# A change to a kernel

A Trainium2 kernel in raw Bass. Each change is traced through the code before it is run; then its result is given, and at the end why.

## The inputs

The reference program's inputs, by name, type and shape:

~~~text
L0_attn_x: float32 [4, 4096, 512]
L0_attn_w_in: float32 [1024, 512]
L0_attn_b_in: float32 [1024]
L0_attn_w_dt: float32 [512, 512]
L0_attn_b_dt: float32 [512]
L0_attn_A_log: float32 [512, 16]
L0_attn_w_B: float32 [16, 512]
L0_attn_b_B: float32 [16]
L0_attn_w_C: float32 [16, 512]
L0_attn_b_C: float32 [16]
L0_attn_D: float32 [512]
L0_attn_w_out: float32 [512, 512]
L0_attn_b_out: float32 [512]
L0_attn_gamma: float32 [512]
L0_attn_beta: float32 [512]
L0_ffn_Win: float32 [512, 64]
L0_ffn_bin_: float32 [64]
L0_ffn_W1: float32 [64, 16]
L0_ffn_b1: float32 [64, 16]
L0_ffn_W2: float32 [64, 16]
L0_ffn_b2: float32 [64]
L0_ffn_Wout: float32 [64, 512]
L0_ffn_bout: float32 [512]
L0_c: float32 [4, 512]
L0_wmod: float32 [512, 3072]
~~~

## The kernel

This version passes the check below. Parts that the changes do not touch are left out, as marked.

~~~python
def build_program(nc, ap, B, L, D, N, M, INNER):
    import concourse.bass as bass
    from concourse import mybir
    from contextlib import ExitStack
    f32 = mybir.dt.float32
    f32r = mybir.dt.float32r
    ALU = mybir.AluOpType
    ACT = mybir.ActivationFunctionType
    T = 128
    P = 128
    KD = D // P
    NB = L // T
    U = 64
    SU = T // U
    UNITS = KD * SU
    G = T // 32
    HN = N // 2
    J = INNER // 2
    EPS = 1e-5
    ctx = ExitStack()
    with ctx:
        def sb(name, shape, dt=f32):
            return ctx.enter_context(nc.sbuf_tensor(name, shape, dt))
        def pb(name, shape):
            return ctx.enter_context(nc.psum_tensor(name, shape, f32))
        def sem(name):
            return ctx.enter_context(nc.semaphore(name))
# ... lines 28 to 64 left out
        dt_t = sb("dt_t", [P, 2, KD, T])
        u_hi = sb("u_hi", [P, D], f32r)
        u_lo = sb("u_lo", [P, D], f32r)
        u_st = sb("u_st", [P, G, D], f32r)
        cb_t = sb("cb_t", [2 * N, T])
        c_st = sb("c_st", [2 * 32, T], f32r)
        b_st = sb("b_st", [P, G, N], f32r)
        b_dg = sb("b_dg", [P, 2, G, N, 32], f32r)
        c_bc = sb("c_bc", [P, 2, N, T])
        decay = sb("decay", [P, KD, SU, N, U])
        dec0 = sb("dec0", [P, 2, SU, N])
        carry = sb("carry", [P, N])
        hs = sb("hs", [P, 4, N, U])
# ... lines 78 to 81 left out
        h2_t = sb("h2_t", [P, KD, T])
        rel = sb("rel", [P, J, T])
        t1 = rel[:, 0:D // T, :].rearrange("p a b -> p (a b)")
        gm = sb("gm", [P, T])
        c_tmp = gm[:, 0:KD * B].rearrange("p (k b) -> p k b", k=KD)
        norm = sb("norm", [P, 3, 10])
        st, mv, lv, rstd = ([norm[:, n, a:z] for n in range(3)] for a, z in ((0, 6), (6, 8), (8, 9), (9, 10)))
        eps = sb("eps", [P, 1])
        idle = sb("idle", [P, 1])
        work = decay[:, :, :, :, :].rearrange("p a b c d -> p (a b c d)")
        wm4 = work[:, 0:KD * 4 * D].rearrange("p (k n) -> p k n", k=KD)
        wmg = work[:, 0:KD * 2 * D].rearrange("p (k n) -> p k n", k=KD)
        row = lambda n: work[:, (2 * KD + n) * D:(2 * KD + n + 1) * D]
        gamma_b, beta_b, wout_b, bout_b, sign, gate_a, gate_b = (row(n) for n in range(7))
        c_rep = row(7).rearrange("p (k n) -> p k n", k=KD)
        b_out = x_res[0:1, 0, :]
        bout_g = sign[64:65]
        b_ps = pb("b_ps", [P, 2, N * U])
        dn = [pb(f"dense{n}", [P, 512]) for n in range(3)]
        pre_ps = dn[2]
        c_bank = [dn[n] for n in (0, 0, 1, 0)]
        small = pb("small", [P, T])
        y_ps = s_ps = small[:, :]
        cb_ps = small[0:2 * N, :]
        bst_ps = small[:, 0:G * N]
        Q = 16
        N_WEIGHTS = 4 + 5 * 2 + 6
        once = """w_loaded b2_loaded wm_loaded wmg_loaded rows_loaded const_zeroed const_masks sel_copied
        neg_done scal_done c_exp c_one c_rcp silu_c mods_ps mods_done c_rep_done gates_ps sign_done gate_done
        bhi_split batch_ready""".split()
        per_block = {
            "SP": dict(ust_loaded=4 * G * Q),
            "Pool": dict(u_done=1, xres_done=1, prod_done=UNITS, tg_done=1, x1_done=1),
            "PE": dict(xt_ps=1, xs_ps=1, v_ps=1, u_ps=1, z_ps=1, cb_made=1, bst_made=1, cbc_ps=4,
                       b_ps_done=UNITS, y_ps_done=KD, ust_free=1, res_ps=1, pre_made=1, x2t_ps=1, s_made=1, g_made=1, out_ps=1),
            "ACT": dict(lv0_done=1, lv1_done=1, lv2_done=1, rstd0_done=1, rstd1_done=1, rstd2_done=1,
                        h_done=KD, ab_done=1, ev_done=1, lnv_done=1, uhi_done=1, ez_done=1, lz_done=1,
                        sig_done=1, cb_done=1, cbc_done=4, dec_done=2 * KD, h2_done=KD, rel_done=J),
            "DVE": dict(st0_done=1, st1_done=1, st2_done=1, mv0_done=1, mv1_done=1, mv2_done=1, xn_done=1,
                        xs_done=1, v_done=1, dt_done=1, ulo_done=1, z_done=1, sz_done=1, chi_done=1,
                        clo_done=1, brep_done=1, bhi_done=1, blo_done=2, bdg_done=1, dec0_done=KD,
                        dec_zeroed=KD, carry_done=UNITS, b_fixed=UNITS, scan_done=UNITS, state_saved=KD,
                        pair_done=KD, yx_done=KD, yz_done=KD, t1_done=1, xn2_done=1, gm_done=1, out_done=1),
        }
        S = {n: sem(n) for n in once + [n for names in per_block.values() for n in names]}
        x_loaded = [sem("x_loaded_even"), sem("x_loaded_odd")]
        stored = [sem("stored_even"), sem("stored_odd")]
        FIRST = 4
        def count_up(eng, name):
            for n, v in per_block[name].items():
                eng.sem_inc(S[n], FIRST * v)
        def x_count(k, p):
            return k * (Q // 2) + (Q - p * (Q // 2))
        def batches(eng, start, part):
            with eng.Fori(0, B) as batch:
                start(batch)
                k = batch * NB + FIRST
                for m, on in ((-2, "e"), (-1, "ef"), (0, "efs"), (1, "efsb")):
                    part(k + m, m % 2, on)
                with eng.Fori(0, (NB - 4) // 2) as pair:
                    for m in (2, 3):
                        part(k + pair * 2 + m, m % 2, "efsbc")
                for m, on in ((-2, "fsbc"), (-1, "sbc"), (0, "bc"), (1, "c")):
                    part(k + (NB + m), m % 2, on)
        blk = ctx.enter_context(nc.Block(no_gpsimd_drain=True))
        @blk.sync
        def _(sp):
            count_up(sp, "SP")
            for n in range(2):
                sp.sem_inc(x_loaded[n], FIRST * Q // 2)
                sp.sem_inc(stored[n], FIRST * Q // 2)
            def load(dst, src):
                sp.dma_start(dst, src).then_inc(S["w_loaded"], Q)
            sp.dma_start(c_t[:, :, :], ap["c_t"]).then_inc(S["c_exp"], Q)
            load(w_in[:, :, :], ap["w_in_t"].rearrange("(k p) n -> p k n", p=P))
            load(w_dt[:, :, :], ap["w_dt_t"].rearrange("(k p) n -> p k n", p=P))
            load(w_out[:, :, :], ap["w_out_t"].rearrange("(k p) n -> p k n", p=P))
            load(w_cb[:, :, :], ap["w_cb_t"].rearrange("(k p) n -> p k n", p=P))
            for h in range(2):
                load(win2[:, :, h * M:(h + 1) * M], ap["Win"].rearrange("(k p) n -> p k n", p=P))
                load(bin2[h * M:(h + 1) * M, :], ap["bin"].rearrange("(p a) -> p a", a=1))
                for dst, src in ((w1, "W1"), (b1, "b1"), (w2, "W2")):
                    load(dst[h * M:(h + 1) * M, :], ap[src][:, h * J:(h + 1) * J])
            load(b_out, ap["b_out"].rearrange("(a n) -> a n", a=1))
            load(b_in[:, :], ap["b_in_c"])
# ... lines 167 to 169 left out
            load(neg_a[:, :, :], ap["A_log_c"])
            sp.wait_ge(S["const_zeroed"], 7)
            sp.dma_start(b2[0:M, :], ap["b2"].rearrange("(p a) -> p a", a=1)).then_inc(S["b2_loaded"], Q)
            sp.wait_ge(S["sel_copied"], 1)
            for n, v in enumerate((0, 1, 3, 4)):
                sp.dma_start(wm4[:, :, n * D:(n + 1) * D],
                             ap["wmod"][:, v * D:(v + 1) * D].rearrange("(k p) n -> p k n", p=P)
                             ).then_inc(S["wm_loaded"], Q)
            sp.wait_ge(S["mods_ps"], 1)
            def load_x(k, p):
                sp.dma_start(x_in[:, p, :], ap["x"][bass.ds((k - FIRST) * T, T), :]).then_inc(x_loaded[p], Q)
            def start(batch):
                k = batch * NB + FIRST
                sp.wait_ge(S["out_done"], k)
                for n, v in enumerate((2, 5)):
                    sp.dma_start(wmg[:, :, n * D:(n + 1) * D],
                                 ap["wmod"][:, v * D:(v + 1) * D].rearrange("(k p) n -> p k n", p=P)
                                 ).then_inc(S["wmg_loaded"], Q)
                for dst, src in ((gamma_b, "gamma"), (beta_b, "beta"), (bout_b, "bout")):
                    sp.dma_start(dst, ap[src].rearrange("(a n) -> a n", a=1).to_broadcast([P, D])
                                 ).then_inc(S["rows_loaded"], Q)
                for h in range(2):
                    sp.dma_start(wout_b[h * M:(h + 1) * M, :], ap["Wout"]).then_inc(S["rows_loaded"], Q)
                load_x(k, 0)
                load_x(k + 1, 1)
            def part(s, p, on):
                f, c, e = s + 1, s - 2, s + 2
                if "c" in on:
                    sp.wait_ge(S["out_done"], c + 1)
                    sp.dma_start(ap["out"][bass.ds((c - FIRST) * T, T), :], x_res[:, p, :]).then_inc(stored[p], Q)
                if "s" in on and "e" in on:
                    sp.wait_ge(S["xres_done"], s + 1)
                    load_x(e, p)
                if "f" in on:
                    sp.wait_ge(S["ust_free"], f + 1)
                    for quad, (src, done) in enumerate(((u_hi, "uhi_done"), (u_hi, "uhi_done"),
                                                        (u_lo, "ulo_done"), (u_lo, "ulo_done"))):
                        sp.wait_ge(S[done], f + 1)
                        for g in range(G):
                            sp.dma_start(u_st[32 * quad:32 * quad + 32, g, :].bitcast(f32),
                                         src[32 * g:32 * g + 32, :].bitcast(f32)).then_inc(S["ust_loaded"], Q)
            batches(sp, start, part)
            for n in range(2):
                sp.wait_ge(stored[n], (B * NB + FIRST) * Q // 2)
        @blk.gpsimd
        def _(gp):
            count_up(gp, "Pool")
            f_sel = work[0:64, 0:N * P].rearrange("p (n c) -> p n c", n=N)
            for t, v in ((ident, 0.0), (mask, 0.0), (sel_b, 0.0), (ones, 1.0), (bias_rows, 0.0), (b2, 0.0)):
                gp.memset(t[:, :].bitcast(f32), v).then_inc(S["const_zeroed"], 1)
            gp.memset(f_sel, 0.0).then_inc(S["const_zeroed"], 1)
            gp.wait_ge(S["const_zeroed"], 7)
            def select(view, base, pattern, n):
                gp.affine_select(out=view, in_=view, compare_op=ALU.not_equal, fill=1.0, base=base,
                                 pattern=pattern, channel_multiplier=1).then_inc(S["const_masks"], 1)
                gp.wait_ge(S["const_masks"], n)
            select(ident[:, :], 0, [[-1, P]], 1)
            for q in range(4):
                select(mask[:, :], -32 * q, [[-1, 32]], 2 + q)
            select(sel_b[:, :], -N, [[-1, N]], 6)
            for q in range(2):
                select(f_sel, -32 * q, [[-1, N], [0, P]], 7 + q)
            def start(batch):
                gp.wait_ge(S["batch_ready"], batch + 1)
            def part(s, p, on):
                f, b, q = s + 1, s - 1, 1 - p
                for u in range(UNITS):
                    j, half = u // SU, u % SU
                    if u == 5 and "f" in on:
                        gp.wait_ge(S["dt_done"], f + 1)
                        gp.wait_ge(S["u_ps"], f)
                        gp.tensor_tensor(u_t[:, :, :], dt_t[:, q, :, :], xs_t[:, q, :, :], ALU.mult
# ... lines 242 to 248 left out
                    if "s" in on:
                        gp.wait_ge(S["scan_done"], s * UNITS + (u + 1))
                        if u == 0:
                            gp.wait_ge(S["cbc_done"], s * 4 + 4)
                        if half == 0:
                            gp.wait_ge(S["y_ps_done"], s * KD + (j - 1))
                        gp.tensor_tensor(pr[:, j % 2, :, half * U:(half + 1) * U], hs[:, u % 4, :, :],
                                         c_bc[:, p, :, half * U:(half + 1) * U], ALU.mult
                                         ).then_inc(S["prod_done"], 1)
                    if u == 3 and "s" in on:
                        gp.wait_ge(x_loaded[p], x_count(s, p))
                        gp.wait_ge(stored[p], x_count(s - 2, p))
                        gp.tensor_tensor(x_res[:, p, :], x_in[:, p, :], shift[:, :], ALU.add
                                         ).then_inc(S["xres_done"], 1)
            batches(gp, start, part)
        @blk.tensor
        def _(pe):
            count_up(pe, "PE")
            mm = nc.tensor.matmul
            pe.wait_ge(S["w_loaded"], Q * N_WEIGHTS)
            pe.wait_ge(S["const_masks"], 8)
            pe.wait_ge(S["silu_c"], 1)
            pe.wait_ge(S["wm_loaded"], Q * 4)
            for m in range(4 * KD):
                for j in range(KD):
                    last = mm(dn[0][:, m * B:(m + 1) * B], wm4[:, j, m * P:(m + 1) * P], c_t[:, j, :],
                              start=(j == 0), stop=(j == KD - 1))
            last.then_inc(S["mods_ps"], 1)
            pe.wait_ge(S["mods_done"], 2)
            def start(batch):
                pe.wait_ge(S["c_rep_done"], batch + 1)
                pe.wait_ge(S["wmg_loaded"], batch * (2 * Q) + 2 * Q)
                pe.wait_ge(S["out_done"], batch * NB + FIRST)
                for n in range(2):
                    for j in range(KD):
                        last = mm(dn[n][:, :], c_rep[:, j, :], wmg[:, j, n * D:(n + 1) * D],
                                  start=(j == 0), stop=(j == KD - 1))
                last.then_inc(S["gates_ps"], 1)
                pe.wait_ge(S["batch_ready"], batch + 1)
            def scan_input(s, p, u):
                j, half = u // SU, u % SU
                if u == 0:
                    pe.wait_ge(S["bdg_done"], s + 1)
                    pe.wait_ge(S["ust_loaded"], s * (4 * G * Q) + 4 * G * Q)
                pe.wait_ge(S["scan_done"], s * UNITS + (u - 1))
                for g in range(2):
                    for h in range(2):
                        bank = b_ps[:, u % 2, h * 512:(h + 1) * 512].rearrange("p (n t) -> p n t", t=U)
                        last = mm(bank[:, :, g * 32:(g + 1) * 32],
                                  u_st[:, 2 * half + g, j * P:(j + 1) * P],
                                  b_dg[:, p, 2 * half + g, h * HN:(h + 1) * HN, :], start=True, stop=True)
                last.then_inc(S["b_ps_done"], 1)
            def sum_states(s, j):
                pe.wait_ge(S["pair_done"], s * KD + (j + 1))
                for n in range(HN):
                    last = mm(y_ps, ident[:, :], pr[:, j % 2, n, :], start=(n == 0),
                              stop=(n == HN - 1))
                last.then_inc(S["y_ps_done"], 1)
            def broadcast_c(f, part4):
                pe.wait_ge(S["clo_done"], f + 1)
                for n in range(4):
                    if part4 == 1 and n == 1:
                        last.then_inc(S["ust_free"], 1)
                    last = mm(c_bank[part4][:, n * T:(n + 1) * T], sel_c[:, 4 * part4 + n, :], c_st[:, :],
                              start=True, stop=True)
                last.then_inc(S["cbc_ps"], 1)
            def transpose4(dst, src, ready):
                for j in range(KD):
                    last = nc.tensor.transpose(dst[:, j * P:(j + 1) * P], src[:, j * P:(j + 1) * P], ident[:, :])
                last.then_inc(ready, 1)
            def project(dst, w, col, src, ready):
                for m in range(KD):
                    for j in range(KD):
                        last = mm(dst[:, m * T:(m + 1) * T], w[:, j, col + m * P:col + (m + 1) * P], src[:, j, :],
                                  start=(j == 0), stop=(j == KD - 1))
                last.then_inc(ready, 1)
            def part(s, p, on):
                f, b, c, q = s + 1, s - 1, s - 2, 1 - p
                small_read = lambda name, v: pe.wait_ge(S[name], v)
                for u in range(UNITS):
                    if u == 0:
                        if "b" in on:
                            pe.wait_ge(S["h2_done"], b * KD)
                            mm(pre_ps[:, :], ones[0:64, :], bias_rows[0:64, :], start=True, stop=False)
                            for j in range(KD):
                                last = mm(pre_ps[:, j * P:(j + 1) * P], h_t[:, q, j, :], ident[:, :], start=False,
                                          stop=False)
                            last.then_inc(S["res_ps"], 1)
                        if "c" in on:
                            if "b" in on:
                                small_read("yx_done", b * KD + 3)
                            pe.wait_ge(S["h2_done"], c * KD + KD)
                            for j in range(KD):
                                last = mm(s_ps, win2[:, j, :], h2_t[:, j, :], start=(j == 0), stop=(j == KD - 1))
                            last.then_inc(S["s_made"], 1)
                        if "f" in on:
                            pe.wait_ge(S["cbc_done"], f * 4)
                            pe.wait_ge(S["xn_done"], f + 1)
                            transpose4(dn[0], xn, S["xt_ps"])
                        if "s" in on:
                            scan_input(s, p, 0)
                            scan_input(s, p, 1)
                    if u == 1:
                        if "s" in on:
                            scan_input(s, p, 2)
                        if "b" in on:
                            small_read("rel_done", b * J)
                            sum_states(b, KD - 1)
                        if "c" in on:
                            if "f" in on:
                                pe.wait_ge(S["h_done"], f * KD + KD)
                            pe.wait_ge(S["rel_done"], c * J + J)
                            for j in range(J):
                                last = mm(dn[0][:, 0:T], w2_dg[:, j, :], rel[:, j, :], start=(j == 0),
                                          stop=(j == J - 1))
                            last.then_inc(S["g_made"], 1)
                    if u == 2:
                        if "s" in on:
                            scan_input(s, p, 3)
                        if "f" in on:
                            pe.wait_ge(S["h_done"], f * KD + KD)
                            if "c" in on:
                                pe.wait_ge(S["gm_done"], c + 1)
                            project(dn[0], w_in, 0, h_t[:, q, :, :], S["xs_ps"])
                        if "c" in on:
                            if "s" in on:
                                pe.wait_ge(S["z_done"], s + 1)
                            pe.wait_ge(S["gm_done"], c + 1)
                            mm(dn[1][:, :], ones[64:P, :], bias_rows[64:P, :], start=True, stop=False)
                            mm(dn[1][:, :], gm[:, :], wout_g[:, :], start=False, stop=True
                               ).then_inc(S["out_ps"], 1)
                    if u == 3:
                        if "f" in on:
                            small_read("yx_done", f * KD - KD)
                            pe.wait_ge(S["xs_done"], f + 1)
                            for j in range(KD):
# ... lines 385 to 387 left out
                        if "s" in on:
                            scan_input(s, p, 4)
                        if "f" in on:
                            project(dn[0], w_dt, 0, xs_t[:, q, :, :], S["v_ps"])
                        if "s" in on:
                            if "f" in on:
                                small_read("cb_done", f + 1)
                            sum_states(s, 0)
                    if u == 4:
                        if "s" in on:
                            scan_input(s, p, 5)
                        if "b" in on:
                            pe.wait_ge(S["yz_done"], b * KD + KD)
# ... lines 401 to 404 left out
                        if "f" in on:
                            if "s" in on:
                                small_read("yx_done", s * KD + 1)
                            pe.wait_ge(S["brep_done"], f + 1)
                            for g in range(G):
# ... lines 410 to 413 left out
                    if u == 5:
                        if "s" in on:
                            scan_input(s, p, 6)
                        if "f" in on:
                            pe.wait_ge(S["v_done"], f + 1)
                            broadcast_c(f, 0)
                            if "c" in on:
                                pe.wait_ge(S["out_done"], c + 1)
                            elif "s" in on:
                                pe.wait_ge(S["z_done"], s + 1)
                            pe.wait_ge(S["u_done"], f + 1)
                            transpose4(dn[1], u_t[:, :, :].rearrange("p a b -> p (a b)"), S["u_ps"])
                        if "s" in on:
                            if "f" in on:
                                small_read("blo_done", f * 2 + 2)
                            sum_states(s, 1)
                    if u == 6:
                        if "s" in on:
                            scan_input(s, p, 7)
                        if "f" in on:
                            for part4, bank_read, v in ((1, "cbc_done", f * 4 + 1), (2, "ulo_done", f + 1),
                                                        (3, "cbc_done", f * 4 + 2)):
                                pe.wait_ge(S[bank_read], v)
                                broadcast_c(f, part4)
                            pe.wait_ge(S["cbc_done"], f * 4 + 3)
                            project(dn[1], w_in, D, h_t[:, q, :, :], S["z_ps"])
                    if u == 7:
                        if "b" in on:
                            pe.wait_ge(S["t1_done"], b + 1)
                            pe.wait_ge(S["xn2_done"], b + 1)
                            transpose4(pre_ps, xn2, S["x2t_ps"])
                        if "s" in on:
                            small_read("yx_done", s * KD + 2)
                            sum_states(s, 2)
            batches(pe, start, part)
        @blk.scalar
        def _(act):
            count_up(act, "ACT")
            A = nc.scalar.activation
            nc.scalar.preload_act_table_set("natural_log_exp_and_others")
            act.wait_ge(S["c_exp"], Q)
            A(c_tmp[:, :, :], c_t[:, :, :], ACT.Exp, scale=-1.0).then_inc(S["c_exp"], 1)
            act.wait_ge(S["w_loaded"], Q * N_WEIGHTS)
            A(neg_a[:, :, :], neg_a[:, :, :], ACT.Exp).then_inc(S["neg_done"], 1)
            def start(batch):
                act.wait_ge(S["scal_done"], 1)
                act.wait_ge(S["batch_ready"], batch + 1)
            def decays(k, p, j, h):
                if h == 0:
                    if j == 0:
                        act.wait_ge(S["dt_done"], k + 1)
                    act.wait_ge(S["scan_done"], k * UNITS + (SU * (j + 1) - UNITS))
                for n in range(h * HN, (h + 1) * HN):
                    last = A(decay[:, j, :, n, :], dt_t[:, p, j, :].rearrange("p (s t) -> p s t", s=SU), ACT.Exp,
                             scale=neg_a[:, j, n:n + 1])
                last.then_inc(S["dec_done"], 1)
            def inv_std(n, k):
                act.wait_ge(S[f"mv{n}_done"], k + 1)
                A(lv[n][:, :], mv[n][:, 1:2], ACT.Ln, bias=eps[:, :]).then_inc(S[f"lv{n}_done"], 1)
                act.wait_ge(S[f"lv{n}_done"], k + 1)
                A(rstd[n][:, :], lv[n][:, :], ACT.Exp, scale=-0.5).then_inc(S[f"rstd{n}_done"], 1)
            def modulate(dst, psum, done, scale, shift_):
                for j in range(KD):
                    A(dst[:, j, :], psum[:, j * T:(j + 1) * T], ACT.Identity, scale=mod[:, scale + j:scale + j + 1],
                      bias=mod[:, shift_ + j:shift_ + j + 1]).then_inc(done, 1)
            def copy_c(f, q, part4):
                act.wait_ge(S["cbc_ps"], f * 4 + (part4 + 1))
                A(c_bc[:, q, 4 * part4:4 * part4 + 4, :], c_bank[part4][:, :].rearrange("p (n t) -> p n t", n=4),
                  ACT.Copy).then_inc(S["cbc_done"], 1)
            def part(s, p, on):
                f, b, c, e, q = s + 1, s - 1, s - 2, s + 2, 1 - p
                for u in range(UNITS):
# ... lines 486 to 493 left out
                            A(rel[:, j, :], s_ps, ACT.Relu, scale=w1[:, j:j + 1], bias=b1[:, j:j + 1]
                              ).then_inc(S["rel_done"], 1)
                    if u == 0 and "f" in on:
                        act.wait_ge(S["xt_ps"], f + 1)
                        act.wait_ge(S["res_ps"], f - 1)
                        modulate(h_t[:, q, :, :], dn[0], S["h_done"], KD, 0)
                    if u == 3 and "f" in on:
                        act.wait_ge(S["cb_made"], f + 1)
                        act.wait_ge(S["brep_done"], f)
                        A(cb_t[:, :], cb_ps, ACT.Identity, bias=b_cb[:, :]).then_inc(S["cb_done"], 1)
                    if u == 2 and "s" in on:
                        act.wait_ge(S["z_done"], s + 1)
                        act.wait_ge(S["dt_done"], s + 1)
                        A(ez[:, :, :], sz_t[:, p, :, :], ACT.Exp, scale=-1.0).then_inc(S["ez_done"], 1)
                        act.wait_ge(S["ez_done"], s + 1)
                        A(ez[:, :, :], ez[:, :, :], ACT.Ln, bias=1.0).then_inc(S["lz_done"], 1)
                        act.wait_ge(S["lz_done"], s + 1)
                        A(ez[:, :, :], ez[:, :, :], ACT.Exp, scale=-1.0).then_inc(S["sig_done"], 1)
                    if u == 4 and "f" in on:
                        act.wait_ge(S["v_done"], f + 1)
                        act.wait_ge(S["sz_done"], f)
                        A(ev[:, :, :], v_t[:, :, :], ACT.Abs).then_inc(S["ab_done"], 1)
                        act.wait_ge(S["ab_done"], f + 1)
                        A(ev[:, :, :], ev[:, :, :], ACT.Exp, scale=-1.0).then_inc(S["ev_done"], 1)
                        act.wait_ge(S["ev_done"], f + 1)
                        A(ev[:, :, :], ev[:, :, :], ACT.Ln, bias=1.0).then_inc(S["lnv_done"], 1)
                    if u == 5 and "b" in on:
                        inv_std(1, b)
                    if u == 5 and "f" in on:
                        act.wait_ge(S["prod_done"], f * UNITS - UNITS)
                        copy_c(f, q, 0)
                        act.wait_ge(S["ust_loaded"], f * (4 * G * Q))
                        act.wait_ge(S["u_ps"], f + 1)
                        A(u_hi[:, :], dn[1][:, :], ACT.Copy).then_inc(S["uhi_done"], 1)
                    if u == 6:
                        if "f" in on:
                            decays(f, q, 0, 0)
                            for part4 in (1, 2, 3):
                                copy_c(f, q, part4)
                        if "b" in on:
                            inv_std(2, b)
                        if "e" in on:
                            inv_std(0, e)
                        if "f" in on:
                            decays(f, q, 0, 1)
                    if u == 7 and "b" in on:
                        act.wait_ge(S["x2t_ps"], b + 1)
                        act.wait_ge(S["s_made"], b)
                        modulate(h2_t, pre_ps, S["h2_done"], 3 * KD, 2 * KD)
                    if u == 7 and "f" in on:
                        decays(f, q, 1, 0)
            batches(act, start, part)
        @blk.vector
        def _(dve):
            count_up(dve, "DVE")
            V = nc.vector
            dve.wait_ge(S["const_masks"], 8)
            V.tensor_copy(sel_c[:, :, :], work[0:64, 0:N * P].rearrange("p (n c) -> p n c", n=N)
                          ).then_inc(S["sel_copied"], 1)
            V.memset(eps[:, :], EPS)
            dve.wait_ge(S["c_exp"], Q + 1)
            V.tensor_scalar(c_tmp[:, :, :], c_tmp[:, :, :], 1.0, None, ALU.add).then_inc(S["c_one"], 1)
            dve.wait_ge(S["c_one"], 1)
# ... lines 557 to 570 left out
            dve.wait_ge(S["mods_ps"], 1)
            for n, plus in enumerate((0.0, 1.0, 0.0, 1.0)):
                last = V.tensor_scalar(mod_all[:, n * KD:(n + 1) * KD, :],
                                       dn[0][:, n * KD * B:(n + 1) * KD * B].rearrange("p (m b) -> p m b", b=B),
                                       plus, None, ALU.add)
            last.then_inc(S["mods_done"], 2)
            def start(batch):
# ... lines 578 to 584 left out
                dve.wait_ge(S["gates_ps"], batch + 1)
                for n, gate in enumerate((gate_a, gate_b)):
                    V.tensor_scalar(sign, dn[n][:, :], 0.0, 2.0, ALU.is_ge, ALU.mult).then_inc(S["sign_done"], 1)
                    dve.wait_ge(S["sign_done"], batch * 6 + (3 * n + 1))
# ... lines 589 to 605 left out
            def set_aside(s, j):
                dve.wait_ge(S["dec_done"], s * (2 * KD) + (2 * j + 2))
                V.tensor_copy(dec0[:, j % 2, :, :], decay[:, j, :, :, 0]).then_inc(S["dec0_done"], 1)
            def zero(s, j):
                dve.wait_ge(S["dec0_done"], s * KD + (j + 1))
                V.memset(decay[:, j, :, :, 0], 0.0).then_inc(S["dec_zeroed"], 1)
            def carry_in(s, u):
                j, half = u // SU, u % SU
                if half == 0:
                    dve.wait_ge(S["dec0_done"], s * KD + (j + 1))
                    dve.wait_ge(S["state_saved"], s * KD + (j + 1 - KD))
                    before = state[:, j, :]
                else:
                    before = hs[:, (u - 1) % 4, :, U - 1]
                    dve.wait_ge(S["scan_done"], s * UNITS + u)
                V.tensor_tensor(carry[:, :], dec0[:, j % 2, half, :], before, ALU.mult).then_inc(S["carry_done"], 1)
            def add_carry(s, u):
                dve.wait_ge(S["carry_done"], s * UNITS + (u + 1))
                dve.wait_ge(S["b_ps_done"], s * UNITS + (u + 1))
                heads = b_ps[:, u % 2, :].rearrange("p (n t) -> p n t", t=U)[:, :, 0]
                V.tensor_tensor(heads, heads, carry[:, :], ALU.add).then_inc(S["b_fixed"], 1)
            def scan(s, u):
                j, half = u // SU, u % SU
                dve.wait_ge(S["b_fixed"], s * UNITS + (u + 1))
                dve.wait_ge(S["dec_zeroed"], s * KD + (j + 1))
                dve.wait_ge(S["prod_done"], s * UNITS + (u - 3))
                V.tensor_tensor_scan(hs[:, u % 4, :, :].rearrange("p n t -> p (n t)"),
                                     decay[:, j, half, :, :].rearrange("p n t -> p (n t)"), b_ps[:, u % 2, :], 0.0,
                                     ALU.mult, ALU.add).then_inc(S["scan_done"], 1)
            def save_state(s, j):
                last = SU * j + SU - 1
                dve.wait_ge(S["scan_done"], s * UNITS + (last + 1))
                V.tensor_copy(state[:, j, :], hs[:, last % 4, :, U - 1]).then_inc(S["state_saved"], 1)
            def add_pairs(s, j):
                dve.wait_ge(S["prod_done"], s * UNITS + SU * (j + 1))
                V.tensor_tensor(pr[:, j % 2, 0:HN, :], pr[:, j % 2, 0:HN, :], pr[:, j % 2, HN:N, :], ALU.add
                                ).then_inc(S["pair_done"], 1)
            def skip_y(s, p, j):
                dve.wait_ge(S["yz_done"], s * KD + j)
                dve.wait_ge(S["y_ps_done"], s * KD + (j + 1))
                V.scalar_tensor_tensor(yx[:, :], xs_t[:, p, j, :], d_skip[:, j:j + 1], y_ps,
                                       ALU.mult, ALU.add).then_inc(S["yx_done"], 1)
            def gate_y(s, p, j):
                dve.wait_ge(S["yx_done"], s * KD + (j + 1))
                V.tensor_tensor(sz_t[:, p, j, :], sz_t[:, p, j, :], yx[:, :], ALU.mult).then_inc(S["yz_done"], 1)
            def moments(n, k, src):
                V.bn_stats(st[n][:, :], src).then_inc(S[f"st{n}_done"], 1)
                dve.wait_ge(S[f"st{n}_done"], k + 1)
                V.memset(idle[:, :], 0.0)
                V.bn_aggr(mv[n][:, :], st[n][:, :]).then_inc(S[f"mv{n}_done"], 1)
            def normalize(n, k, dst, src, done):
                dve.wait_ge(S[f"rstd{n}_done"], k + 1)
                V.tensor_scalar(dst, src, mv[n][:, 0:1], rstd[n][:, :], ALU.subtract, ALU.mult).then_inc(done, 1)
            def bias4(dst, psum, bias, done):
                V.tensor_tensor(dst, psum[:, :].rearrange("p (k t) -> p k t", k=KD),
                                bias.unsqueeze(2).to_broadcast([P, KD, T]), ALU.add).then_inc(done, 1)
            def add_bias(f, q):
                dve.wait_ge(S["v_ps"], f + 1)
                dve.wait_ge(S["u_ps"], f)
                bias4(v_t[:, :, :], dn[0], b_dt[:, :], S["v_done"])
            def split_c(f):
                dve.wait_ge(S["cb_done"], f + 1)
                dve.wait_ge(S["cbc_ps"], f * 4)
                V.tensor_copy(c_st[0:32, :], cb_t[:, :]).then_inc(S["chi_done"], 1)
                dve.wait_ge(S["bst_made"], f)
                V.tensor_copy(b_rep[:, :, :, :],
                              cb_t[:, :].rearrange("p (g o t) -> p g o t", g=G, o=1
                                                   ).to_broadcast([2 * N, G, 4, 32])
                              ).then_inc(S["brep_done"], 1)
                dve.wait_ge(S["chi_done"], f + 1)
                V.tensor_tensor(c_st[32:64, :], cb_t[:, :], c_st[0:32, :].bitcast(f32), ALU.subtract
                                ).then_inc(S["clo_done"], 1)
            def softplus(f, q):
                dve.wait_ge(S["lnv_done"], f + 1)
                V.scalar_tensor_tensor(dt_t[:, q, :, :].rearrange("p k t -> p (k t)"),
                                       v_t[:, :, :].rearrange("p k t -> p (k t)"), 0.0,
                                       ev[:, :, :].rearrange("p k t -> p (k t)"), ALU.max, ALU.add
                                       ).then_inc(S["dt_done"], 1)
            def split_b(f):
                dve.wait_ge(S["bst_made"], f + 1)
                dve.wait_ge(S["bdg_done"], f)
                src = bst_ps.rearrange("p (g n) -> p g n", g=G)
                V.tensor_copy(b_st[:, :, :], src).then_inc(S["bhi_done"], 1)
                dve.wait_ge(S["bhi_done"], f + 1)
                for quad in (1, 3):
                    rows = slice(32 * quad, 32 * quad + 32)
                    V.tensor_tensor(b_st[rows, :, :], src[rows], b_st[rows, :, :].bitcast(f32),
                                    ALU.subtract).then_inc(S["blo_done"], 1)
            def spread_b(f, q):
                dve.wait_ge(S["blo_done"], f * 2 + 2)
                for g in range(G):
                    last = V.tensor_tensor(
                        b_dg[:, q, g, :, :], mask[:, :].unsqueeze(1).to_broadcast([P, N, 32]),
                        b_st[:, g, :].bitcast(f32).unsqueeze(2).to_broadcast([P, N, 32]), ALU.mult)
                last.then_inc(S["bdg_done"], 1)
            def part(s, p, on):
# ... lines 702 to 705 left out
                if "s" in on:
# ... lines 707 to 709 left out
                    add_carry(s, 0)
                    scan(s, 0)
                if "b" in on:
                    add_pairs(b, KD - 1)
                if "s" in on:
                    carry_in(s, 1)
                    set_aside(s, 1)
                    add_carry(s, 1)
                    zero(s, 1)
                    scan(s, 1)
                if "s" in on:
                    carry_in(s, 2)
                    save_state(s, 0)
                    add_carry(s, 2)
                    scan(s, 2)
                if "b" in on:
                    skip_y(b, q, 3)
                if "c" in on:
                    dve.wait_ge(S["g_made"], c + 1)
                    dve.wait_ge(S["out_ps"], c)
                    V.tensor_scalar(gm[:, :], dn[0][:, 0:T], b2[:, :], None, ALU.add).then_inc(S["gm_done"], 1)
                if "b" in on:
                    gate_y(b, q, 3)
                if "s" in on:
                    carry_in(s, 3)
                    set_aside(s, 2)
                    add_carry(s, 3)
                    zero(s, 2)
                    scan(s, 3)
                    add_pairs(s, 0)
                if "f" in on:
                    dve.wait_ge(S["xs_ps"], f + 1)
                    bias4(xs_t[:, q, :, :], dn[0], b_in[:, 0:KD], S["xs_done"])
                if "c" in on:
                    dve.wait_ge(S["out_ps"], c + 1)
                    V.tensor_tensor(x_res[:, p, :], x_res[:, p, :], dn[1][:, :], ALU.add
                                    ).then_inc(S["out_done"], 1)
                if "s" in on:
                    dve.wait_ge(S["sig_done"], s + 1)
                    V.tensor_tensor(sz_t[:, p, :, :], sz_t[:, p, :, :], ez[:, :, :], ALU.mult
                                    ).then_inc(S["sz_done"], 1)
                    carry_in(s, 4)
                    save_state(s, 1)
                    add_carry(s, 4)
                if "f" in on:
                    dve.wait_ge(S["v_ps"], f + 1)
                    dve.wait_ge(S["u_ps"], f)
                    bias4(v_t[:, :, :], dn[0], b_dt[:, :], S["v_done"])
                if "s" in on:
                    scan(s, 4)
                if "f" in on:
                    split_c(f)
                if "s" in on:
                    skip_y(s, p, 0)
                    add_pairs(s, 1)
                    dve.wait_ge(S["sz_done"], s + 1)
                    gate_y(s, p, 0)
                if "f" in on:
                    softplus(f, q)
                if "b" in on:
                    dve.wait_ge(S["pre_made"], b + 1)
                    moments(1, b, pre_ps[:, :])
                if "f" in on:
                    split_b(f)
                if "s" in on:
                    carry_in(s, 5)
                    set_aside(s, 3)
                    add_carry(s, 5)
                    zero(s, 3)
                if "b" in on:
                    dve.wait_ge(S["g_made"], b)
                    normalize(1, b, t1, pre_ps[:, :], S["t1_done"])
                if "s" in on:
                    scan(s, 5)
                if "f" in on:
                    dve.wait_ge(S["uhi_done"], f + 1)
                    V.tensor_tensor(u_lo[:, :], dn[1][:, :], u_hi[:, :].bitcast(f32), ALU.subtract
                                    ).then_inc(S["ulo_done"], 1)
                if "s" in on:
                    carry_in(s, 6)
                    skip_y(s, p, 1)
                    save_state(s, 2)
                    add_carry(s, 6)
                    gate_y(s, p, 1)
                    scan(s, 6)
                if "b" in on:
                    dve.wait_ge(S["x1_done"], b + 1)
# ... lines 797 to 803 left out
                if "s" in on:
                    add_pairs(s, 2)
                if "s" in on:
                    carry_in(s, 7)
# ... lines 808 to 814 left out
                if "s" in on:
                    skip_y(s, p, 2)
                    scan(s, 7)
                    gate_y(s, p, 2)
                    save_state(s, 3)
            batches(dve, start, part)
def kernel(L0_attn_x, L0_attn_w_in, L0_attn_b_in, L0_attn_w_dt, L0_attn_b_dt, L0_attn_A_log, L0_attn_w_B,
# ... lines 822 to 828 left out
    B, L, D = L0_attn_x.shape
    N = L0_attn_A_log.shape[1]
    M, INNER = L0_ffn_W1.shape
    P = 128
# ... lines 833 to 848 left out
    ap = {n: nc.dram_tensor(f"in_{n}", v.shape, mybir.dt.from_np(v.dtype), kind="ExternalInput").ap()
          for n, v in arrays.items()}
    ap["out"] = nc.dram_tensor("out_dram", (B * L, D), mybir.dt.float32, kind="ExternalOutput").ap()
# ... lines 852 to 855 left out
~~~

## The check

Each version is built for the chip and then run in the instruction-level simulator with its race detector on. The run must end, and the outputs must be finite and agree with the reference within bounds. A version can fail by a data race, a semaphore race, a deadlock, NaN or inf, wrong values, a read of memory that it has not written, or a refusal by the build. The simulator fills memory that was never written with NaN and refuses most reads of bytes that still belong to an earlier tile.

## Change 1, to the kernel above

~~~diff
--- before.py
+++ after.py
@@ -110,7 +110,7 @@
         neg_done scal_done c_exp c_one c_rcp silu_c mods_ps mods_done c_rep_done gates_ps sign_done gate_done
         bhi_split batch_ready""".split()
         per_block = {
-            "SP": dict(ust_loaded=4 * G * Q),
+            "SP": dict(ust_loaded_0=2 * G * Q, ust_loaded_1=2 * G * Q),
             "Pool": dict(u_done=1, xres_done=1, prod_done=UNITS, tg_done=1, x1_done=1),
             "PE": dict(xt_ps=1, xs_ps=1, v_ps=1, u_ps=1, z_ps=1, cb_made=1, bst_made=1, cbc_ps=4,
                        b_ps_done=UNITS, y_ps_done=KD, ust_free=1, res_ps=1, pre_made=1, x2t_ps=1, s_made=1, g_made=1, out_ps=1),
@@ -202,12 +202,15 @@
                     load_x(e, p)
                 if "f" in on:
                     sp.wait_ge(S["ust_free"], f + 1)
-                    for quad, (src, done) in enumerate(((u_hi, "uhi_done"), (u_hi, "uhi_done"),
-                                                        (u_lo, "ulo_done"), (u_lo, "ulo_done"))):
-                        sp.wait_ge(S[done], f + 1)
-                        for g in range(G):
-                            sp.dma_start(u_st[32 * quad:32 * quad + 32, g, :].bitcast(f32),
-                                         src[32 * g:32 * g + 32, :].bitcast(f32)).then_inc(S["ust_loaded"], Q)
+                    for half in range(SU):
+                        for quad, (src, done) in enumerate(((u_hi, "uhi_done"), (u_hi, "uhi_done"),
+                                                            (u_lo, "ulo_done"), (u_lo, "ulo_done"))):
+                            if half == 0:
+                                sp.wait_ge(S[done], f + 1)
+                            for g in range(half * G // SU, (half + 1) * G // SU):
+                                sp.dma_start(u_st[32 * quad:32 * quad + 32, g, :].bitcast(f32),
+                                             src[32 * g:32 * g + 32, :].bitcast(f32)
+                                             ).then_inc(S[f"ust_loaded_{half}"], Q)
             batches(sp, start, part)
             for n in range(2):
                 sp.wait_ge(stored[n], (B * NB + FIRST) * Q // 2)
@@ -289,7 +292,8 @@
                 j, half = u // SU, u % SU
                 if u == 0:
                     pe.wait_ge(S["bdg_done"], s + 1)
-                    pe.wait_ge(S["ust_loaded"], s * (4 * G * Q) + 4 * G * Q)
+                if u < SU:
+                    pe.wait_ge(S[f"ust_loaded_{half}"], s * (2 * G * Q) + 2 * G * Q)
                 pe.wait_ge(S["scan_done"], s * UNITS + (u - 1))
                 for g in range(2):
                     for h in range(2):
@@ -300,6 +304,7 @@
                 last.then_inc(S["b_ps_done"], 1)
             def sum_states(s, j):
                 pe.wait_ge(S["pair_done"], s * KD + (j + 1))
+                pe.wait_ge(S["yx_done"], s * KD + j)
                 for n in range(HN):
                     last = mm(y_ps, ident[:, :], pr[:, j % 2, n, :], start=(n == 0),
                               stop=(n == HN - 1))
@@ -347,9 +352,9 @@
                             transpose4(dn[0], xn, S["xt_ps"])
                         if "s" in on:
                             scan_input(s, p, 0)
+                    if u == 1:
+                        if "s" in on:
                             scan_input(s, p, 1)
-                    if u == 1:
-                        if "s" in on:
                             scan_input(s, p, 2)
                         if "b" in on:
                             small_read("rel_done", b * J)
@@ -443,7 +448,6 @@
                             pe.wait_ge(S["xn2_done"], b + 1)
                             transpose4(pre_ps, xn2, S["x2t_ps"])
                         if "s" in on:
-                            small_read("yx_done", s * KD + 2)
                             sum_states(s, 2)
             batches(pe, start, part)
         @blk.scalar
@@ -522,7 +526,7 @@
                     if u == 5 and "f" in on:
                         act.wait_ge(S["prod_done"], f * UNITS - UNITS)
                         copy_c(f, q, 0)
-                        act.wait_ge(S["ust_loaded"], f * (4 * G * Q))
+                        act.wait_ge(S["ust_loaded_1"], f * (2 * G * Q))
                         act.wait_ge(S["u_ps"], f + 1)
                         A(u_hi[:, :], dn[1][:, :], ACT.Copy).then_inc(S["uhi_done"], 1)
                     if u == 6:
@@ -751,17 +755,16 @@
                     carry_in(s, 4)
                     save_state(s, 1)
                     add_carry(s, 4)
+                    scan(s, 4)
+                    add_pairs(s, 1)
                 if "f" in on:
                     dve.wait_ge(S["v_ps"], f + 1)
                     dve.wait_ge(S["u_ps"], f)
                     bias4(v_t[:, :, :], dn[0], b_dt[:, :], S["v_done"])
-                if "s" in on:
-                    scan(s, 4)
                 if "f" in on:
                     split_c(f)
                 if "s" in on:
                     skip_y(s, p, 0)
-                    add_pairs(s, 1)
                     dve.wait_ge(S["sz_done"], s + 1)
                     gate_y(s, p, 0)
                 if "f" in on:
~~~

### Trace

**Step 1. Hunks in order.**
- `per_block["SP"]`: `ust_loaded` becomes `ust_loaded_0` and `ust_loaded_1`, 2·G·Q per block each.
- SP `part`: the u_st loads are issued half by half, g 0–1 and then g 2–3, each half on its own semaphore.
- PE `scan_input`: waits for half 0 at u=0 and half 1 at u=1.
- PE `sum_states`: gains `wait_ge(yx_done, s*KD + j)`, which guards bank `small`.
- PE `part`: `scan_input(s, p, 1)` moves under `u == 1`.
- PE u=7: the `small_read("yx_done", s*KD + 2)` goes.
- ACT u=5: waits on `ust_loaded_1` only before writing `u_hi`.
- DVE: `scan(s, 4)` and `add_pairs(s, 1)` move ahead of the v bias, touching hs slot 0, b_ps buffer 0 and pr slot 1.

**Step 2. Counts.** G=4, SU=2, Q=16. `range(half * G // SU, (half + 1) * G // SU)` gives g=0,1 and then g=2,3. Each half has 4 quads × 2 g = 8 DMAs, 8·16 = 128 = 2·G·Q. `count_up` gives each name 4·128 = 512. For block 4, PE waits for 4·128+128 = 640, which is 512 plus this block's 128. For block 5 it waits for 768. The counts agree on the first, middle and last trips. The new names enter `S` through `per_block`. There is one semaphore more in all, roughly a hundred in use.

**Step 3. Does half 0 hold what scan_input(s, 0) reads?** The operand is `u_st[:, 2 * half + g, ...]`. At u=0 this is g 0,1, and at u=1 it is g 2,3. With `if u < SU`, `half` equals u, so the waits name 0 and then 1. For u=2 to 7 PE has passed both waits in its own stream. Each full count means that all the data of that half landed, provided no later DMA adds to it. Block f+1's DMAs need `ust_free` at f+2, which PE raises in the following part only after its waits for the block in hand. The early increments that the Trainium skill's DMA page warns of when DMAs in flight share a semaphore cannot come from a later block.

**Step 4. Sources of the loads.** The waits for `uhi_done` and `ulo_done` now stand under `half == 0`. SP has passed both before half 1 begins, and both cover the whole buffers. Overwriting u_st needs `ust_free` at f+1, raised by the n=0 matmul of `broadcast_c(f, 1)` at PE u=6, after `scan_input(s, p, 7)`. Matmuls complete in program order, so both halves have been read.

**Step 5. ACT writes u_hi: are the half-0 DMA reads over?** This is the suspicious place. `act.wait_ge(S["ust_loaded_1"], f * (2 * G * Q))` does not name half 0's semaphore, and DMAs on one queue do not complete in FIFO order. The next line is `act.wait_ge(S["u_ps"], f + 1)`. PE raises that in part s at u=5, after `scan_input(s, p, 0)` at u=0 waited for `ust_loaded_0` at s·128+128 = f·128. For f=6, s=5, PE waited for 768 = 6·128, so block 5's half-0 loads had finished. In the "ef" part no scan runs. In batch 0, f=4 and nothing was loaded before. In batch 1, f=NB+4, and block NB+3 was scanned in part NB+3, earlier in PE's stream. So the order holds through `u_ps`.

u_lo is written by DVE after `uhi_done` at f+1, so it inherits this. Block f's increments on `ust_loaded_1` come only after ACT raises `uhi_done`, so they cannot meet this wait early.

**Step 6. PE move of scan_input(s, 1).** At u=0 it stood last, and at u=1 it stands first. Nothing lies between the two places, so the emitted stream is the same. It waits for scan_done s·8+0, which is previous-block work. The new wait for `ust_loaded_1` depends on loads that SP can finish without PE beyond `ust_free`, already raised in the earlier part. No cycle.

**Step 7. New wait in sum_states.**
- (b, 3) at u=1 needs b·4+3, raised by `skip_y(b, 2)` at the end of DVE's part b.
- (s, 0) at u=3 needs s·4, raised by `skip_y(b, q, 3)`, which precedes `scan(s, 3)` and needs only PE's u=1 sum. At batch 0, s=4 needs 16, the initial value. At batch 1 all of the previous batch's skip_y calls have run, since the "bc" part has b.
- (s, 1) at u=5 needs s·4+1, raised by `skip_y(s, p, 0)`, which needs y_ps_done s·4+1 from PE u=3.
- (s, 2) needs s·4+2, the same value as the removed line.

Each prerequisite lies earlier on both engines. The removed wait is fully replaced.

**Step 8. scan(s, 4) moved.** Its waits are b_fixed s·8+5, from `add_carry(s, 4)` just above; dec_zeroed s·4+3, from `zero(s, 2)` earlier; and prod_done s·8+1, Pool's product u=0, which frees hs slot 0. `add_carry` already needed PE's b_ps_done s·8+5, and PE issues `scan_input(s, p, 4)` before the v projection. The explicit b_fixed wait covers the same-engine read of heads, so losing bias4 as a neighbour costs nothing. b_ps buffer 0 is next written by `scan_input(s, p, 6)`, after scan_done s·8+5.

**Step 9. add_pairs(s, 1) moved: can it hang?** It waits for prod_done s·8+4, the products u=0..3. Product 2 needs y_ps_done s·4+0, which is `sum_states(b, 3)` at PE u=1. Its pair_done comes from `add_pairs(b, KD - 1)` early in DVE's part. Product 3 needs scan_done s·8+4, from `scan(s, 3)`, already issued. Pool's `dt_done` wait is at u=5, after product 3. In the first part, y_ps_done 16 is the initial value.

Lines 242 to 248 of Pool are left out. They hold tg and x1 work, and t1 for block b is made later on DVE in either order, so nothing printed points to a dependency at u≤3 on the v bias. pr slot 1 is not read by `sum_states(s, 0)`, which uses slot 0. Its old reader (b, 3) finished before product 2.

**Step 10. Things now behind the scan.** PE issues the v projection, then waits for `cb_done` and pair_done s·4+1. ACT's u=3 copy needs cb_made and an old brep_done, neither of which needs v_done. bias4 still waits for v_ps f+1 and u_ps f. dn[0] is next overwritten by `broadcast_c(f, 0)` after `v_done`. `split_c` and `skip_y(s, p, 0)` keep their waits and relative order. `gate_y` keeps sz_done and yx_done. `carry_in(s, 5)` waits for scan_done s·8+5, now met sooner. `save_state(s, 1)` reads hs slot 3, while scan 4 writes slot 0.

**Step 11. Other DVE neighbours.** `carry` is rewritten by `carry_in(s, 5)` only after `scan(s, 4)` waited for b_fixed, so the earlier read is over. No operand changes shape or memory, and no storage is added. ACT lines 486 to 493 hold decays and rel work. The printed waits they could carry are on scan_done values that come no later than before.

**Step 12. Weighing.** No fault was followed to an end. The riskiest access is ACT's write of u_hi against half-0 DMA reads, closed by `act.wait_ge(S["u_ps"], f + 1)` together with PE's wait on `ust_loaded_0` before scan 0. Second is the earlier `add_pairs(s, 1)`, whose Pool chain needs only earlier work. The forecast is a pass, with a small remainder for the unseen lines.

Verdict before the run: it passes the check (chance of passing: 88 in 100).

### Result

The version passed the check.

## Why change 1 passed

A near version failed with a data race:

~~~text
PsumBankConflict: PSUM bank conflict (core 0): PE WRITE(small) and the earlier DVE READ(small) both use PSUM bank 7, partitions 0-31, and nothing orders them: the earlier instruction is DVE instruction #2492 and engine PE is only synchronized with DVE instructions through #2491.
[cut]
~~~

From that version to this one:

~~~diff
--- before.py
+++ after.py
@@ -305,4 +305,5 @@
             def sum_states(s, j):
                 pe.wait_ge(S["pair_done"], s * KD + (j + 1))
+                pe.wait_ge(S["yx_done"], s * KD + j)
                 for n in range(HN):
                     last = mm(y_ps, ident[:, :], pr[:, j % 2, n, :], start=(n == 0),
@@ -448,5 +449,4 @@
                             transpose4(pre_ps, xn2, S["x2t_ps"])
                         if "s" in on:
-                            small_read("yx_done", s * KD + 2)
                             sum_states(s, 2)
             batches(pe, start, part)
~~~

The easiest break is PSUM bank `small`, through DVE's earlier `add_pairs(s, 1)`. In the kernel before the change it followed `skip_y(s, p, 0)`, which reads `y_ps`. PE's `pair_done` wait at s·4+2 in `sum_states(s, 1)` therefore also covered that read.

After the move, `pair_done` is raised before the read. Where a part has "f", `small_read("blo_done", f * 2 + 2)` still covers it, because `split_b` follows `skip_y(s, p, 0)`. In the "sbc" part that guard is absent. The new `pe.wait_ge(S["yx_done"], s * KD + j)` closes the gap: for j=1 it asks for s·4+1, the increment of `skip_y(s, p, 0)`.

The near version lacks this line; of the sums, only `sum_states(s, 2)` at u == 7 has a `yx_done` wait directly before it. Its message names a PE write and a DVE read of `small`, with PE synchronized through #2491 and the read at #2492. Without "f", `add_pairs(s, 1)` and `skip_y(s, p, 0)` are neighbours on DVE, so they are likely those two; the message names no call.

The deciding rule, that two engines' accesses to one PSUM bank and quadrant must be ordered, is in the message and in the Trainium skill's PSUM page, which reports a hardware error and wrong data on trn2. A chip run of the near version: not run.

The trace in hindsight. Step 1 quotes the deciding line and says that it guards bank `small`. Step 7 rightly gives j=1 the value s·4+1 from `skip_y(s, p, 0)`, but uses it only to rule out a deadlock. Steps 9 and 12 weigh the moved `add_pairs(s, 1)` as a possible hang and as the second risk, without noting that `pair_done` stopped covering the read of `small`. So the main danger was closed by a line the trace saw, but the trace never says which read had lost its guard. The recounted values 128, 512, 640 and 768 hold. Step 5's order through `u_ps` holds in the code. Steps 9 and 11 rested partly on left-out lines 242 to 248 and 486 to 493; the pass settles these doubts for the check only.

To carry over. When an instruction that raises a semaphore moves ahead of a PSUM read on the same engine, list every waiter that relied on it to cover that read. Check each one in the parts where other guards are switched off, such as the tail parts without "f".
